# A change to a kernel

A Trainium2 kernel in raw Bass. Each change is traced through the code before it is run; then its result is given, and at the end why.

## The inputs

From the reference program:

~~~python
kernel_name = 'mk_vit_tower_cls_d1_tok_img1024_r4_669928'
~~~

The reference program's inputs, by name, type and shape:

~~~text
x: float32 [32, 256, 256, 1]
cls_tok: float32 [1, 1, 256]
L0_tok_Wa: float32 [1024, 1]
L0_tok_ba: float32 [1]
L0_tok_Wd1: float32 [3072, 3]
L0_tok_bd1: float32 [3]
L0_tok_Wd2: float32 [12288, 3]
L0_tok_bd2: float32 [3]
L0_tok_Wd3: float32 [49152, 3]
L0_tok_bd3: float32 [3]
L0_attn_R: float32 [256, 256]
L0_ffn_gate_w: float32 [8, 256]
L0_ffn_ln_gamma: float32 [256]
L0_ffn_ln_beta: float32 [256]
L0_ffn_fc1s: float32 [8, 1024, 256]
L0_ffn_b1s: float32 [8, 1024]
L0_ffn_fc2s: float32 [8, 256, 1024]
L0_ffn_b2s: float32 [8, 256]
~~~

## The kernel

This version passes the check below. Parts that the changes do not touch are left out, as marked.

~~~python
from contextlib import ExitStack
import concourse.bass as bass
from concourse import mybir
ALU = mybir.AluOpType
ACT = mybir.ActivationFunctionType
AX_X = mybir.AxisListType.X
F32 = mybir.dt.float32
F32R = mybir.dt.float32r
BF16 = mybir.dt.bfloat16
F16 = mybir.dt.float16
I32 = mybir.dt.int32
P = 128
NB = 32
# ... lines 14 to 16 left out
NT = 257
NE = 8
NF = 1024
KTOK = NB * NT // NE
NJ = 10
CG = 8
# ... lines 23 to 30 left out
ROUNDS = 12
# ... lines 32 to 40 left out
def build_program(nc, x, cls_tok, Wa, ba, Wd1, bd1, Wd2, bd2, Wd3, bd3, R, gate_w, gate_wT, gamma, beta,
                  fc1T, b1, fc2T, b2, b2T, const, out, debug=None):
    ctx = ExitStack()
    with ctx:
        def sb(name, shape, dt=F32):
            return ctx.enter_context(nc.sbuf_tensor(name, shape, dt))
        def sem(name):
            return ctx.enter_context(nc.semaphore(name))
        rows = nc.dram_tensor("rows", [NB * NT, DG], F32).ap()
        out_rows = out.rearrange("b t d -> (b t) d")
        bank = [ctx.enter_context(nc.psum_tensor(f"bank{i}", [P, 512], F32)) for i in range(8)]
        Zb, Hb, Tb, Rb, Sb, Pb, Ab0, Ab1 = bank
# ... lines 53 to 55 left out
        Lb = [bank[0], bank[1], bank[6]]
        RB = [{1: [bank[3 * h + k][:, 0:384] for k in range(3)], 3: [bank[3 * h + k][:, 384:480] for k in range(3)],
               2: [bank[6][:, 0:192], bank[6][:, 192:384], bank[7][:, 0:192]]} for h in range(NH)]
        RA = [bank[3 * h][:, 480:512] for h in range(NH)]
        C = sb("C", [P, NCONST])
        def cst(name):
            return C[:, CONST[name][0]:CONST[name][1]]
        ident = cst("ident")
# ... lines 64 to 66 left out
        gam = sb("gam", [P, 2])
        bet = sb("bet", [P, 2])
# ... lines 69 to 77 left out
        V = sb("V", [P, 2, NT])
        ge = sb("ge", [P, 2, NT])
        eq = sb("eq", [P, 2, NT])
        sc = sb("sc", [P, 2, NT])
        one = sb("one", [P, NT])
# ... lines 83 to 87 left out
        Tf = sb("Tf", [P, 2])
# ... lines 89 to 95 left out
        mm2 = sb("mm2", [P, 2])
        cgt = sb("cgt", [P, 2])
        need = sb("need", [P, 2])
        tot = sb("tot", [P, 2])
        beg = sb("beg", [P, 2])
        fin = sb("fin", [P, 2])
        begM = sb("begM", [P, 5, 2])
        finM = sb("finM", [P, 5, 2])
        TB = sb("TB", [P, 2, NT + 3], BF16)
# ... lines 105 to 111 stand in the diff
        rowf = sb("rowf", [P, 9])
        idx = [sb(f"idx{i}", [P, 9], I32) for i in range(2)]
        sidx = [sb(f"sidx{i}", [P, 9], I32) for i in range(2)]
        b2b = [sb(f"b2b{i}", [P, D]) for i in range(2)]
        ot = [sb(f"ot{i}", [P, D]) for i in range(2)]
        bn0 = sb("bn0", [P, NH, 6])
# ... lines 118 to 122 left out
        sgn = [bank[0][:, 0:NT], bank[6][:, 0:NT], bank[7][:, 0:NT], jk[:, :]]
        levelp = bank[5][:, 0:5 * ROUNDS + 3]
        phase = ExitStack()
        def sb(name, shape, dt=F32):
            return phase.enter_context(nc.sbuf_tensor(name, shape, dt))
# ... lines 128 to 158 left out
        ET = [sb(f"ET{i}", [P, 2, NT]) for i in range(2)]
        GT = [sb(f"GT{i}", [P, 2, NE + NT]) for i in range(2)]
# ... lines 161 to 196 left out
        yT = [[ctx.enter_context(nc.sbuf_tensor(f"y{'hl'[i]}{p}", [P, 2, 384], F32R)) for i in range(2)]
# ... lines 198 to 201 left out
        names = """ld_const ld_x0 ld_x1 ld_x2 ld_x3 ld_par ld_band0 ld_band1 ld_band2 ld_band3 ld_bias ld_cls cvt wp wp_part wp_v rep lg_mm lg_m lg_r z_mm z_c z_e bw_t bw_c w8_mm w8 wide
# ... lines 203 to 205 left out
            gt_c gt_t gt_v vt_st vsp_t vsp levels v_set thr0 thr1 tc by_v0 by_v1 by_a0 by_a1 pass0 pass1 next0 next1 try0 try1 tlo0 tlo1 tf0 tf1 tk_c tk_mm oh_begun oh_first
            ohd smm smc ixc ixd wld0 wld1 bld0 bld1 whi wlo0 wlo1 hhi hlo yhi yr gat00 gat01 gat02 gat10 gat11 gat12 yt_t yt hmm hact om oadd omul omt oev obk scat0 scat1 scat2 idc""".split()
        s = {n: sem(n) for n in names}
        def after(eng, name, count):
            if not isinstance(count, int) or count > 0:
                eng.wait_ge(s[name], count)
# ... lines 212 to 215 left out
        W0, W1 = NE + 129, NE + NT
# ... lines 217 to 226 left out
        def spread_blocks(ops, m):
            blocks = OB[:, bass.ds(m.n, 1), :].rearrange("p b (g k) -> p (b g) k", k=CG)
            wide = [P, LEAF, P // CG, CG]
            return ops.tensor_tensor(OP[m.p].rearrange("p g (r k) -> p g r k", k=CG),
                                     blocks.unsqueeze(2).to_broadcast(wide),
                                     cst("blocks").rearrange("p (r k) -> p r k", k=CG).unsqueeze(1).to_broadcast(wide),
# ... lines 233 to 241 left out
                for k in range(UNROLL):
                    emit(*images(i, k, False))
            for k in range(TAIL, NB + LAG):
                emit(*images(0, k, True))
        class Job:
# ... lines 247 to 258 stand in the diff
        OT_AT, OB_AT = (2, 4, 6), (3, 5, 7)
        TURN_AT, HIGH_AT, LOW_AT, BACK_AT = 3, 4, 5, 6
        WHIGH_AT = (1, 3)
        def flat(weights, half):
            return weights[:, :, :].rearrange("p a b -> p (a b)")[:, half * NF:(half + 1) * NF]
# ... lines 264 to 270 left out
        def back_bank(t):
            return bank[4 + t % 2][:, 0:D] if t < 8 else bank[4][:, D:2 * D]
        def jobs(eng, emit):
            def one(el, k):
                if isinstance(el, int) and el == 0 and k < 3:
# ... lines 276 to 280 left out
                last = isinstance(el, int) and el == 3
                emit(Job(el, k - 1) if k or not isinstance(el, int) or el else None, Job(el, k),
                     Job(el, k + 1) if not last or k < 5 else None,
                     [(Job(el, f), t) for f, t in tiles if not last])
            for k in range(6):
                one(0, k)
            with eng.Fori(1, 3) as el:
                for k in range(6):
                    one(el, k)
            for k in range(6):
                one(3, k)
# ... lines 292 to 294 left out
        def _(sp):
# ... lines 296 to 303 left out
            for q in range(4):
                part = slice((q // 2) * HB * CG, (q // 2 + 1) * HB * CG)
                sp.dma_start(XH[:, q % 2, :, part], xh[:, q % 2, :, part]).then_inc(s[f"ld_x{q}"], 16)
                if q == 1:
                    sp.dma_start(clsb[:, :], cls_tok.rearrange("a b d -> (a b) d").partition_broadcast(P)
                                 .rearrange("p a d -> p (a d)")).then_inc(s["ld_cls"], 16)
                    sp.dma_start(gwb[:, :, :], gate_w.unsqueeze(0).partition_broadcast(P)
# ... lines 311 to 314 left out
            sp.dma_start(gam[:, :], gamma).then_inc(s["ld_par"], 16)
            sp.dma_start(bet[:, :], beta).then_inc(s["ld_par"], 16)
# ... lines 317 to 326 left out
            def emit(_t, _nxt, _a, _b, _c, _d, _e, m):
                if m:
                    dst = out_img[bass.ds(m.n, 1), D:].rearrange("b (h p d) -> p (b h) d", h=NH, p=P)
                    sp.wait_ge(s["base"], m.n + 1)
                    sp.dma_start(dst, Bs[m.p][:, :, :]).then_inc(s[f"base_st{m.p}"], 16)
                    dst = rows_img[bass.ds(m.n, 1), DG:].rearrange("b (h p d) -> p (b h) d", h=NH, p=P)[:, :, 0:D]
                    sp.wait_ge(s["yp"], m.n + 1)
# ... lines 334 to 340 stand in the diff
                    sp.dma_start(raw[:, part], (fc1T, fc2T)[layer][bass.ds(e, 1), :, part].rearrange("e p c -> p (e c)"))\
                        .then_inc(s[f"wld{half}"], 16)
                if layer:
                    after(sp, "oadd", (q - 1) * 6)
                    sp.dma_start(b2b[eh][:, :], b2[bass.ds(e, 1), :].partition_broadcast(P).rearrange("p e d -> p (e d)"))\
# ... lines 346 to 355 left out
            with sp.Fori(1, 4) as el:
                for eh in range(2):
                    for layer in range(2):
                        weights(el, eh, layer)
# ... lines 360 to 362 left out
        def _(po):
            g = nc.gpsimd
            g.memset(mhalf[:, :], -0.5).then_inc(s["zero"], 1)
            g.iota(iot[:, :], [[1, KTOK]], base=0, channel_multiplier=0, allow_small_or_imprecise_dtypes=True)\
# ... lines 367 to 370 left out
            def columns(m):
                after(po, "xc", m.n)
                after(po, "z_done", m.n - 1)
                xv = XS[:, :, :, bass.ds(m.n, 1), :].rearrange("p h g b c -> p h g (b c)")
# ... lines 375 to 377 left out
                g.tensor_tensor(dst[:, :, 128:256].rearrange("p h (g c) -> p h g c", c=CG // 2), x0, x1, ALU.subtract)
                po.wait_ge(s["xc_l"], m.n + 1)
                g.tensor_tensor(dst[:, :, 0:64], L1[:, :, 0::2], L1[:, :, 1::2], ALU.add)
                g.tensor_tensor(dst[:, :, 64:128], L1[:, :, 0::2], L1[:, :, 1::2], ALU.subtract).then_inc(s["xc"], 1)
# ... lines 382 to 385 left out
            def emit(t, nxt, _a, b, _c, d, e, m):
                st = ST[t.p]
                if d:
                    po.wait_ge(s["eg_ev"], d.n + 1)
                    apart(po)
                    g.tensor_copy(TEG[:, bass.ds(d.n, 1), :, :].rearrange("p b h e -> p (b h) e"), Ex[d.r][:, :, D:DG])\
                        .then_inc(s["teg"], 1)
                if e:
                    po.wait_ge(s["u"], e.n + 1)
                    apart(po)
                    g.tensor_copy(TUG[:, bass.ds(e.n, 1), :, :].rearrange("p b h e -> p (b h) e"), U[e.p][:, :, D:DG])\
# ... lines 397 to 415 left out
                g.tensor_copy(TST[:, bass.ds(t.n, 1), :].rearrange("p b k -> p (b k)"), st[:, :]).then_inc(s["tab"], 1)
# ... lines 417 to 436 left out
            def low(eh, q, layer, half):
                hi, lo = (w1s, w2s)[layer][eh]
                po.wait_ge(s["whi"], (q * 2 + layer) * 2 + half + 1)
                rest = g.tensor_tensor(flat(lo, half), raw[:, half * NF:(half + 1) * NF], flat(hi, half), ALU.subtract)
                rest.then_inc(s[f"wlo{half}"], 1)
            po.wait_ge(s["gt_v"], 2)
            for layer in range(2):
                for half in range(2):
                    po.wait_ge(s[f"wld{half}"], (layer + 1) * 16)
# ... lines 446 to 503 left out
        def _(act):
# ... lines 505 to 509 left out
            A = nc.scalar
# ... lines 511 to 516 left out
            def mix_exp(i):
                act.wait_ge(s["z_c"], 3 * i + 3)
                A.activation(z2[:, i, 1:NJ], z2[:, i, 1:NJ], ACT.Exp)
                A.activation(z2[:, i, 0:1], zz[:, i, 0:1], ACT.Exp, scale=-1.0).then_inc(s["z_e"], 1)
# ... lines 521 to 526 left out
            def base_rows(m, h):
                if h == 0:
                    after(act, f"base_st{m.p}", m.h * 16)
                half = A.activation(Bs[m.p][:, h, :], H1[m.r][:, h, :], ACT.Identity,
                                    bias=N6[1 - m.p][:, 2 + h:3 + h], scale=O1[1 - m.p][:, h:h + 1])
                if h == 1:
                    half.then_inc(s["base"], 1)
            def emit(t, _nxt, _a, b, c, d, _e, m):
                if isinstance(t.n, int) and t.n == EARLY + 8:
                    act.wait_ge(s["gt_c"], 6)
                    A.activation(GM[:, 0:EARLY, :, :], GL[:, 0:EARLY, :, :], ACT.Tanh).then_inc(s["gt_t"], 1)
                if isinstance(t.n, int) and t.n == 2:
                    act.wait_ge(s["cls_d"], 3)
                    A.activation(cgl[:, :], cgl[:, :], ACT.Tanh).then_inc(s["cls_a"], 1)
                if isinstance(t.n, int) and t.n == 3:
                    act.wait_ge(s["lg_mm"], 2)
                    mix_exp(1)
                if c:
                    after(act, "sm", c.n - 1)
                    act.wait_ge(s["et"], c.n + 1)
                    A.activation(ET[c.p][:, :, 1:NT], Tb[:, :].rearrange("p (c t) -> p c t", c=2), ACT.Copy)\
                        .then_inc(s["et_ev"], 1)
                if d:
# ... lines 550 to 553 left out
                    A.activation(Pr[d.p][:, 0:129], Sb[:, KEYS[0][0]:KEYS[0][1]], ACT.Exp, bias=nmx[d.p][:, 0:1],
                                 accum_out=rsm[d.p][:, 0:1])
                    A.activation(Pr[d.p][:, 129:386], Sb[:, KEYS[1][0]:KEYS[1][1]], ACT.Exp, bias=nmx[d.p][:, 1:2],
                                 accum_out=rsm[d.p][:, 1:2]).then_inc(s["pexp"], 1)
                old = t.back(LAG + 1) if not isinstance(t.n, int) or t.n > LAG else None
                if old:
                    base_rows(old, 0)
                if d:
                    after(act, "av", d.n - 1)
                    act.wait_ge(s["pt"], d.n + 1)
                    A.activation(PTS[d.p][:, :], Pb[:, 0:384], ACT.Copy).then_inc(s["pt_ev"], 1)
                if old:
                    base_rows(old, 1)
                if c:
                    act.wait_ge(s["er"], c.n + 1)
                    A.activation(GT[c.p][:, :, NE + 1:], Rb[:, :].rearrange("p (c t) -> p c t", c=2), ACT.Copy)\
                        .then_inc(s["er_ev"], 1)
                if b:
                    after(act, "av", b.n - 3)
                    act.wait_ge(s["nrm"], t.n + 1)
                    for h in range(NH):
                        last = A.activation(Ex[b.r][:, h, 0:D], hc[b.r][:, h, :], ACT.Identity,
                                            bias=N6[t.p][:, h:h + 1], scale=ST[t.p][:, 8 + h:9 + h])
                    last.then_inc(s["hcE"], 1)
                if m:
                    after(act, f"yp_st{m.p}", m.h * 16)
                    act.wait_ge(s["nrm"], t.n + 1)
                    for h in range(NH):
                        last = A.activation(Yp[m.p][:, h, :], H1[m.r][:, h, :], ACT.Identity,
                                            bias=N6[t.p][:, 4 + h:5 + h], scale=ST[t.p][:, 12 + h:13 + h])
                    last.then_inc(s["yp"], 1)
                if isinstance(t.n, int) and t.n == 4:
# ... lines 586 to 588 left out
                base_rows(Step(0, NB - 1), h)
            act.wait_ge(s["pt"], NB)
            act.wait_ge(s["pt_ev"], NB)
            A.activation(levelp, cst("levels"), ACT.Copy).then_inc(s["levels"], 1)
            def high(eh, q, layer, half):
                hi = (w1s, w2s)[layer][eh][0]
# ... lines 595 to 605 stand in the diff
            act.wait_ge(s["v_set"], 1)
            for r in range(ROUNDS):
                for eh in range(2):
                    after(act, f"try{eh}", r)
                    for j, k in enumerate((1, 3)):
                        tried = T4[eh][r % 2] if r else cst("levels")
                        with nc.allow_low_precision(reason="sums of 257 signs are exact in 16 bits"):
                            last = A.activation(sgn[2 * eh + j], V[:, eh, :], ACT.Sign, bias=tried[:, k:k + 1], scale=-1.0,
                                                accum_out=cna[eh][:, j:j + 1])
                    last.then_inc(s[f"by_a{eh}"], 1)
            def hidden(cur, f):
                n = cur.j * 8 + f + 1
                h = Lb[ring(cur, f)]
                act.wait_ge(s["hmm"], n)
                apart(act)
                A.activation(h[:, 0:cur.w], h[:, 0:cur.w], ACT.Gelu_apprx_tanh,
                             bias=b1s[:, bass.ds(cur.e, 1), f]).then_inc(s["hact"], 1)
                act.wait_ge(s["hact"], n)
                A.activation(hT[cur.p][0][:, f, 0:cur.w], h[:, 0:cur.w], ACT.Copy).then_inc(s["hhi"], 1)
            def weighed(prev, t):
# ... lines 626 to 634 left out
                A.activation(ob[t % 3][0:m, :], src, ACT.Copy,
                             scale=yg[prev.eh][0:m, t, bass.ds(prev.e + D, 1)]).then_inc(s["omul"], 1)
            def emit(prev, cur, nxt, _tiles):
                for f in SLICES:
                    if cur:
                        hidden(cur, f)
                    if cur and cur.q_next and cur.c != 1 and f in WHIGH_AT:
                        high(1 - cur.eh, cur.q + 1, cur.c // 2, WHIGH_AT.index(f))
# ... lines 643 to 653 left out
        def _(pe):
            T = nc.tensor
            pe.wait_ge(s["ld_const"], 16)
            def repeat(lv, h, out_, k):
                r = D >> lv + 1
                if lv == 3:
                    w, src = cst("rep3")[0:32, h * P:(h + 1) * P], slice(0, 32)
                else:
                    w, src = cst(f"rep{lv}")[h * r:(h + 1) * r, :], slice(h * r, (h + 1) * r)
# ... lines 663 to 728 left out
            def emit(t, _nxt, a, _b, c, d, _e, _m):
# ... lines 730 to 759 left out
                if d:
# ... lines 761 to 763 left out
                    for q, c0 in enumerate((1, 130, 258)):
                        last = T.transpose(Pb[:, q * P:(q + 1) * P], Pr[d.p][:, c0:c0 + P], ident)
# ... lines 766 to 771 left out
                if d:
                    after(pe, "u", d.n)
                    pe.wait_ge(s["pt_ev"], d.n + 1)
                    T.matmul(Ab[0][:, 0:DG], PTS[d.p][:, 0:P], Ex[d.r][:, 0, :], start=True, stop=True)
                    T.matmul(Ab[1][:, 0:DG], PTS[d.p][:, P:2 * P], Ex[d.r][:, 0, :], start=True, stop=False)
                    T.matmul(Ab[1][:, 0:DG], PTS[d.p][:, 2 * P:3 * P], Ex[d.r][:, 1, :], start=False, stop=True)\
                        .then_inc(s["av"], 1)
                if c:
                    after(pe, "pexp", c.n)
                    pe.wait_ge(s["er_ev"], c.n + 1)
                    for h, (c0, w) in enumerate(((0, W0), (W0, W1))):
                        for j in range(2):
                            T.matmul(Sb[:, c0:c0 + w], ET[c.p][:, j, 1 + h * P:1 + (h + 1) * P], GT[c.p][:, j, 0:w],
                                     start=(j == 0), stop=False)
                        last = T.matmul(Sb[:, c0 + w - P:c0 + w], identb[:, :], causalb[:, :], start=False, stop=True)
# ... lines 787 to 791 left out
            for h in range(NH):
                for eh in range(2):
                    q = 2 * h + eh
                    last = T.transpose(bank[0][:, q * P:(q + 1) * P],
                                       GV[:, h, eh, :, :].rearrange("p e b -> p (e b)"), ident)
            last.then_inc(s["vsp"], 1)
            for r in range(ROUNDS):
                for eh in range(2):
                    after(pe, f"pass{eh}", r - 1)
                    total = bank[1 + 2 * eh + r % 2]
                    T.matmul(total[:, 0:3], cst("same"), kcol[:, 0:3], start=True, stop=False)
                    pe.wait_ge(s[f"by_v{eh}"], r + 1)
                    T.matmul(total[:, 2:3], sameh[:, :], cnd[eh][:, 0:1], start=False, stop=False)
                    pe.wait_ge(s[f"by_a{eh}"], r + 1)
                    T.matmul(total[:, 0:2], samen[:, :], cna[eh][:, :], start=False, stop=True).then_inc(s[f"thr{eh}"], 1)
            for eh in range(2):
                pe.wait_ge(s[f"pass{eh}"], ROUNDS - 1)
                total = bank[1 + 2 * eh + ROUNDS % 2]
                T.matmul(total[:, 0:2], cst("same"), kcol[:, 2:4], start=True, stop=False)
                pe.wait_ge(s[f"by_v{eh}"], ROUNDS + 1)
# ... lines 812 to 822 stand in the diff
                if t == 0:
# ... lines 824 to 846 stand in the diff
            def token_term(prev, u, n):
                t, (f, i, k) = prev.t0 + u, TERMS[n]
                at = u * P
                if n == 0:
                    after(pe, "oadd", prev.q * 6 + t - 1)
# ... lines 852 to 855 left out
                mm = T.matmul(bank[4 + t % 2][:, 0:D], hT[prev.p][i][:, f, at:at + P], w2s[prev.eh][k][:, f, :],
# ... lines 857 to 859 left out
            def tail_term(prev, d, n):
# ... lines 861 to 865 left out
                mm = T.matmul(bank[4 + d][:, 0:TAIL_W], w2s[prev.eh][i][:, f, d * P:(d + 1) * P],
# ... lines 867 to 869 left out
            def tail_back(prev):
                pe.wait_ge(s["oev"], prev.q * 2 + 2)
                for d in range(2):
                    for t in range(prev.t0, prev.t1):
                        m, at = SLOTS[t], (t - prev.t0) * P
                        last = T.transpose(back_bank(t)[0:m, d * P:(d + 1) * P], oT[:, d, at:at + m], ident)
                last.then_inc(s["obk"], 1)
            def emit(prev, cur, nxt, tiles):
                if cur:
# ... lines 879 to 885 stand in the diff
                    if prev:
                        if prev.c == 0 and f == 0:
                            for half in range(2):
                                pe.wait_ge(s[f"wlo{half}"], prev.q * 2 + 2)
                        for u, n in second(prev, f):
                            (token_term if prev.c < 2 else tail_term)(prev, u, n)
                        if prev.c == 2 and f == BACK_AT:
                            tail_back(prev)
                    if nxt and f == TURN_AT:
# ... lines 895 to 900 stand in the diff
                if t == 5:
                    turn(Job(0, 0))
            jobs(pe, emit)
        @block.vector
        def _(dve):
# ... lines 906 to 908 left out
            v.tensor_scalar(sameh[:, :], cst("same"), 8.0, None, ALU.mult)
            v.tensor_scalar(samen[:, :], cst("same"), -4.0, None, ALU.mult)
            v.memset(kcol[:, 0:2], 4.0 * NT - 8.0 * (KTOK - 0.5) / NB)
            v.memset(kcol[:, 2:4], -8.0 * (KTOK - 0.5) / NB)
            v.tensor_copy(causalb[:, :], cst("causal")).then_inc(s["cvt"], 1)
            parts = [0]
            def weights_as_image(lv, h):
                B, sign = RB[h][lv], cst("sign")[:, lv - 1:lv]
                bs = bsum[h][lv]
                v.scalar_tensor_tensor(out=bs, in0=B[2], scalar=sign, in1=bs, op0=ALU.mult, op1=ALU.add)\
# ... lines 919 to 923 left out
                for q, op in ((0, ALU.add), (1, ALU.subtract)):
                    for u in range(1 << (lv - 1)):
                        last = v.scalar_tensor_tensor(out=dst[:, :, q, u, :], in0=B[0].rearrange("p (x j) -> p x j", j=3),
# ... lines 927 to 929 left out
            for h in range(NH):
# ... lines 931 to 933 left out
                v.tensor_copy(WP[:, h, :, 0:1].rearrange("p (x u) j -> p x (u j)", u=8),
                              RA[h].unsqueeze(2).to_broadcast([P, 32, 8]))
# ... lines 936 to 940 left out
            def link(ins):
                k[0] += 1
                ins.then_inc(s["cls_t2"], 1)
                dve.wait_ge(s["cls_t2"], k[0])
            s["cls_t2"] = sem("cls_chain")
            link(v.bn_stats(cbn[:, :], clsb[:, :]))
            link(v.bn_aggr(cst8[:, 0:2], cbn[:, :]))
# ... lines 948 to 950 left out
            link(v.tensor_scalar(CX[:, 0:D], clsb[:, :], cst8[:, 0:1], cst8[:, 3:4], ALU.subtract, ALU.mult))
            for e in range(NE):
                last = v.tensor_tensor_reduce(out=junk[:, :], in0=CX[:, 0:D], in1=gwb[:, e, :], scale=1.0, scalar=0.0,
                                              op0=ALU.mult, op1=ALU.add, accum_out=CX[:, D + e:D + e + 1])
                last = link(last)
            link(v.tensor_tensor(ch[:, 0:D], clsb[:, :], CX[:, 0:D], ALU.add))
# ... lines 957 to 995 left out
            def mix_in(i):
# ... lines 997 to 1001 left out
                v.tensor_tensor(three(z2[:, i, 1:NJ]), three(zz[:, i, 1:NJ]),
                                mx3[:, i, :].unsqueeze(2).to_broadcast([HB, 3, 3]), ALU.subtract).then_inc(s["z_c"], 1)
# ... lines 1004 to 1069 left out
            def emit(t, _nxt, a, _b, c, d, _e, _m):
# ... lines 1071 to 1092 left out
                if a:
# ... lines 1094 to 1098 left out
                    v.tensor_tensor(I1[:, :, 1::2], I2[:, :, :], Z[:, :, 64:128], ALU.subtract).then_inc(s["inv"], 1)
                    dve.wait_ge(s["inv"], a.n + 1)
                    v.tensor_tensor(hc[a.r][:, :, 0::2], I1[:, :, :], Z[:, :, 128:256], ALU.add)
                    v.tensor_tensor(hc[a.r][:, :, 1::2], I1[:, :, :], Z[:, :, 128:256], ALU.subtract).then_inc(s["q"], 1)
# ... lines 1103 to 1169 left out
            last = v.tensor_copy(V[:, :, 1:NT].rearrange("p a (h t) -> p a h t", h=NH),
                                 bank[0][:, :].rearrange("p (h a t) -> p a h t", h=NH, a=2))
# ... lines 1172 to 1177 left out
            def tries(r, eh):
                return T4[eh][r % 2] if r else cst("levels")
            def count(r, eh):
                after(dve, f"try{eh}", r)
                v.tensor_scalar(ge[:, eh, :], V[:, eh, :], tries(r, eh)[:, 2:3], None, ALU.is_ge, ALU.add,
                                accum_out=cnd[eh][:, 0:1]).then_inc(s[f"by_v{eh}"], 1)
# ... lines 1184 to 1186 left out
            def thresholds_passed(r, eh, n):
                dve.wait_ge(s[f"thr{eh}"], r + 1)
                v.tensor_scalar(pas[:, 0:n], bank[1 + 2 * eh + r % 2][:, 0:n], 0.0, None, ALU.is_ge, ALU.add,
                                accum_out=passed[eh][:, :]).then_inc(s[f"pass{eh}"], 1)
                dve.wait_ge(s[f"pass{eh}"], r + 1)
            def decide(r, eh):
                thresholds_passed(r, eh, 3)
                dve.wait_ge(s[f"next{eh}"], r + 1)
                v.scalar_tensor_tensor(out=T4[eh][(r + 1) % 2][:, :], in0=distance(r).to_broadcast([P, 4]),
                                       scalar=passed[eh][:, :], in1=N4[eh][:, :], op0=ALU.mult, op1=ALU.add)\
                    .then_inc(s[f"try{eh}"], 1)
            def last_places(eh):
# ... lines 1199 to 1206 left out
                for k in range(2):
                    last = v.tensor_scalar((ge, eq)[k][:, eh, :], V[:, eh, :], T2[eh][:, k:k + 1], None, ALU.is_ge, ALU.add,
                                           accum_out=cnd[eh][:, k:k + 1])
                last.then_inc(s[f"by_v{eh}"], 1)
            def found(eh):
                thresholds_passed(ROUNDS, eh, 2)
                v.scalar_tensor_tensor(out=Tf[:, eh:eh + 1], in0=levelp[:, 5 * ROUNDS + 2:5 * ROUNDS + 3],
                                       scalar=passed[eh][:, :], in1=Tl[:, eh:eh + 1], op0=ALU.mult, op1=ALU.add)\
                    .then_inc(s[f"tf{eh}"], 1)
# ... lines 1216 to 1218 left out
            for r in range(ROUNDS - 1):
                for eh in range(2):
                    decide(r, eh)
                    count(r + 1, eh)
            for eh in range(2):
# ... lines 1224 to 1274 stand in the diff
                if t == 0:
                    if not isinstance(job.q, int) or job.q > 1:
# ... lines 1277 to 1312 stand in the diff
                                hT[cur.p][0][:, f, 0:cur.w], ALU.subtract).then_inc(s["hlo"], 1)
            def with_bias(prev, t):
                m = SLOTS[t]
                if t == 0:
                    dve.wait_ge(s[f"bld{prev.eh}"], (prev.el + 1) * 16)
# ... lines 1318 to 1322 left out
                v.tensor_tensor(ot[t % 2][0:m, :], bank[4 + t % 2][0:m, 0:D], b2b[prev.eh][0:m, :], ALU.add)\
                    .then_inc(s["oadd"], 1)
            def tail_bias(prev, d):
# ... lines 1326 to 1329 left out
                v.tensor_scalar(oT[:, d, :], bank[4 + d][:, 0:TAIL_W], b2c[:, bass.ds(prev.e, 1), d], None,
                                ALU.add).then_inc(s["oev"], 1)
            def emit(prev, cur, nxt, tiles):
                for f in SLICES:
                    if cur:
                        low_hidden(cur, f)
# ... lines 1336 to 1338 left out
                            with_bias(prev, prev.t0 + u)
                        elif u < 2:
                            tail_bias(prev, u)
                    if nxt and f == TURN_AT:
                        scaled(nxt)
                    if nxt and f == LOW_AT:
# ... lines 1345 to 1350 stand in the diff
            for t in range(3):
                place(Job(0, 0), t)
            one_hot(Job(0, 0), 3 * P, KTOK, "ohu", "ohd")
            for t in range(3, 9):
# ... lines 1355 to 1361 stand in the diff
    import numpy as np
    c = np.zeros((P, NCONST), np.float32)
    def put(name, a):
        c[:a.shape[0], CONST[name][0]:CONST[name][1]] = a
    put("ident", np.eye(P))
# ... lines 1367 to 1380 left out
    same = own[:, None] == own[None, :]
    put("same", same)
    put("before", same & (img[:, None] < img[None, :]))
    put("causal", np.where(q[None, :] <= q[:, None], 0.0, MASKED))
    put("sign", np.stack([1.0 - 2.0 * ((q >> (lv - 1)) & 1) for lv in (1, 2, 3)], 1))
    put("slot", q[:, None] + P * np.arange(9)[None, :])
    put("batch", img[:, None])
# ... lines 1388 to 1393 left out
    for g in range(LEAF):
        for p in range(P):
# ... lines 1396 to 1404 left out
            row = haar[p, 0:CG]
            mixed[j, :, g, :] += (1 / 8, 1 / 8, 1 / 4, 1 / 2)[g] * scale[p] * np.outer(row, row)
# ... lines 1407 to 1412 left out
    put("owner", own[:, None] == np.arange(5)[None, :])
# ... lines 1414 to 1451 left out
~~~

## The check

Each version is built for the chip and then run in the instruction-level simulator with its race detector on. The run must end, and the outputs must be finite and agree with the reference within bounds. A version can fail by a data race, a semaphore race, a deadlock, NaN or inf, wrong values, a read of memory that it has not written, or a refusal by the build. The simulator fills memory that was never written with NaN and refuses most reads of bytes that still belong to an earlier tile.

## Change 1, to the kernel above

~~~diff
--- before.py
+++ after.py
@@ -105,7 +105,6 @@
         iot = sb("iot", [P, KTOK])
         ohu = sb("ohu", [P, KTOK], BF16)
         oh = sb("oh", [P, KTOK], BF16)
-        SM = sb("SM", [P, 9, 3])
         rk = sb("rk", [P, 9])
         pos = sb("pos", [P, 9])
         jk = sb("jk", [P, NT], BF16)
@@ -247,12 +246,15 @@
             def __init__(self, el, k):
                 self.k, self.el, self.eh, self.c = k % 6, el + k // 6, k // 3 % 2, k % 3
                 self.q, self.j, self.p = self.el * 2 + self.eh, el * 6 + k, k % 2
-                self.e = self.el + 4 * self.eh
+                self.e = self.q
+                self.half, self.group = (self.q // 4, self.q % 4) if isinstance(self.q, int) else (1, self.q - 4)
                 self.q_next = not (isinstance(self.q, int) and self.q == NE - 1)
                 self.t0, self.t1 = CHUNKS[self.c]
                 self.w = sum(SLOTS[self.t0:self.t1])
         def place_bank(job, t):
             return bank[6 + t % 2] if isinstance(job.q, int) and job.q == 0 else bank[7]
+        def OTHERS(job):
+            return job and isinstance(job.j, int) and job.j == 3
         SLICES = range(NF // P)
         CUT = {3: (11, 22, 32, 42, 52, 62, 72, 72), 2: (10, 20, 30, 40, 48, 48, 48, 48)}
         TERMS = [(f, i, k) for f in SLICES for i, k in PARTS]
@@ -334,7 +336,7 @@
                     sp.dma_start(dst, Yp[m.p][:, :, :]).then_inc(s[f"yp_st{m.p}"], 16)
             steps(sp, emit)
             def weights(el, eh, layer):
-                q, e = el * 2 + eh, el + 4 * eh
+                q = e = el * 2 + eh
                 for half in range(2):
                     part = slice(half * NF, (half + 1) * NF)
                     after(sp, f"wlo{half}", q * 2 + layer)
@@ -595,11 +597,10 @@
                 act.wait_ge(s[f"wld{half}"], (q * 2 + layer + 1) * 16)
                 A.activation(flat(hi, half), raw[:, half * NF:(half + 1) * NF], ACT.Copy).then_inc(s["whi"], 1)
             def high_rows(job):
-                act.wait_ge(s["yr"], job.j + 1)
                 after(act, "hmm", (job.j - 1) * 8)
                 for d in range(2):
-                    last = A.activation(yT[job.p][0][:, d, 0:job.w], bank[2 + d][:, 0:job.w], ACT.Copy)
-                last.then_inc(s["yhi"], 1)
+                    act.wait_ge(s["yr"], job.j * 2 + d + 1)
+                    A.activation(yT[job.p][0][:, d, 0:job.w], bank[2 + d][:, 0:job.w], ACT.Copy).then_inc(s["yhi"], 1)
             act.wait_ge(s["gt_c"], 12)
             A.activation(GM[:, EARLY:NB, :, :], GL[:, EARLY:NB, :, :], ACT.Tanh).then_inc(s["gt_t"], 1)
             A.activation(gelu0[:, :], GM[:, 0, 0, 0:1], ACT.Gelu_apprx_tanh)
@@ -812,11 +813,15 @@
                 T.matmul(total[:, 0:2], sameh[:, :], cnd[eh][:, :], start=False, stop=True).then_inc(s[f"thr{eh}"], 1)
             for eh in range(2):
                 pe.wait_ge(s[f"pass{eh}"], ROUNDS + 1)
-            pe.wait_ge(s["tk_c"], 1)
-            T.matmul(bank[2][:, 0:2], cst("same"), cgt[:, :], start=True, stop=True)
-            T.matmul(bank[3][:, 0:2], cst("before"), tot[:, :], start=True, stop=True).then_inc(s["tk_mm"], 1)
-            pe.wait_ge(s["tk_c"], 2)
-            T.matmul(bank[4][:, 0:2], cst("before"), tot[:, :], start=True, stop=True).then_inc(s["tk_mm"], 1)
+            def asked(half, total):
+                pe.wait_ge(s["tk_c"], 2 * half + 1)
+                T.matmul(total[:, 0:1], cst("same"), cgt[:, half:half + 1], start=True, stop=True)
+                T.matmul(total[:, 1:2], cst("before"), tot[:, half:half + 1], start=True, stop=True).then_inc(s["tk_mm"], 1)
+            def begun(half, total):
+                pe.wait_ge(s["tk_c"], 2 * half + 2)
+                T.matmul(total[:, 2:3], cst("before"), tot[:, half:half + 1], start=True, stop=True).then_inc(s["tk_mm"], 1)
+            asked(0, bank[2])
+            begun(0, bank[2])
             def place(job, t):
                 n, m = job.q * 9 + t, SLOTS[t]
                 split = isinstance(job.q, int) and job.q == 0
@@ -824,23 +829,27 @@
                     pe.wait_ge(s["oh_first" if split else "ohd"], job.q + 1)
                 if t == 3 and split:
                     pe.wait_ge(s["ohd"], 1)
+                if t == 0 and isinstance(job.q, int) and job.q == 3:
+                    pe.wait_ge(s["tc"], 2)
                 after(pe, "smc", n - 1 if isinstance(job.q, int) and job.q == 0 else n)
-                T.matmul(place_bank(job, t)[0:m, 0:NT + 3], oh[:, t * P:t * P + m], TB[:, job.eh, :], start=True,
+                T.matmul(place_bank(job, t)[0:m, 0:NT + 3], oh[:, t * P:t * P + m], TB[:, job.half, :], start=True,
                          stop=True).then_inc(s["smm"], 1)
             def turn(job):
-                after(pe, "yt", job.j)
+                after(pe, "yt", job.j * 2)
                 pe.wait_ge(s[f"gat{job.eh}{job.c}"], 48 * (job.el + 1))
                 for d in range(2):
                     for t in range(job.t0, job.t1):
                         m, at = SLOTS[t], (t - job.t0) * P
                         last = T.transpose(bank[2 + d][:, at:at + m], yg[job.eh][0:m, t, d * P:(d + 1) * P],
                                            ident[0:m, 0:m])
-                last.then_inc(s["yt_t"], 1)
+                    last.then_inc(s["yt_t"], 1)
             def first(cur, f):
                 after(pe, "hlo", cur.j * 8 + f - 2)
                 if f == 2 and isinstance(cur.j, int) and cur.j == 0:
                     pe.wait_ge(s["smc"], 9)
                 for n, (d, i, k) in enumerate((d, i, k) for d in range(2) for i, k in PARTS):
+                    if f == 0 and n % 3 == 0:
+                        pe.wait_ge(s["yt"], cur.j * 2 + d + 1)
                     last = T.matmul(Lb[ring(cur, f)][:, 0:cur.w], w1s[cur.eh][i][:, d, f * P:(f + 1) * P],
                                     yT[cur.p][k][:, d, 0:cur.w], start=(n == 0), stop=(n == 5))
                 last.then_inc(s["hmm"], 1)
@@ -879,7 +888,6 @@
                     if cur.c == 0:
                         for half in range(2):
                             pe.wait_ge(s[f"wlo{half}"], cur.q * 2 + 1)
-                    pe.wait_ge(s["yt"], cur.j + 1)
                 for f in SLICES:
                     if cur:
                         first(cur, f)
@@ -895,6 +903,11 @@
                         turn(nxt)
                     for tile in spread(tiles, f, 8):
                         place(*tile)
+                    if OTHERS(cur):
+                        if f == 1:
+                            asked(1, bank[7])
+                        if f == 5:
+                            begun(1, bank[7])
             pe.wait_ge(s["tc"], 1)
             for t in range(9):
                 place(Job(0, 0), t)
@@ -1224,51 +1237,58 @@
                 last_places(eh)
             for eh in range(2):
                 found(eh)
-            for eh in range(2):
-                dve.wait_ge(s[f"tf{eh}"], 1)
-            for eh in range(2):
-                v.tensor_scalar(ge[:, eh, :], V[:, eh, :], Tf[:, eh:eh + 1], None, ALU.is_gt, ALU.add,
-                                accum_out=cgt[:, eh:eh + 1])
-                last = v.tensor_scalar(eq[:, eh, :], V[:, eh, :], Tf[:, eh:eh + 1], None, ALU.is_equal, ALU.add,
-                                       accum_out=tot[:, eh:eh + 1])
-            last.then_inc(s["tk_c"], 1)
-            dve.wait_ge(s["tk_c"], 1)
-            for eh in range(2):
-                last = v.tensor_tensor_scan(sc[:, eh, :], one[:, :], eq[:, eh, :], 0.0, ALU.mult, ALU.add)
-            dve.wait_ge(s["tk_mm"], 1)
-            v.tensor_scalar(need[:, :], bank[2][:, 0:2], -1.0, float(KTOK), ALU.mult, ALU.add)
-            link(v.tensor_copy(mm2[:, :], bank[3][:, 0:2]))
-            link(v.tensor_tensor(need[:, :], need[:, :], mm2[:, :], ALU.subtract))
-            for eh in range(2):
-                last = v.scalar_tensor_tensor(out=eq[:, eh, :], in0=sc[:, eh, :], scalar=need[:, eh:eh + 1],
-                                              in1=eq[:, eh, :], op0=ALU.is_le, op1=ALU.mult)
-            link(last)
-            link(v.tensor_tensor(ge[:, :, :], ge[:, :, :], eq[:, :, :], ALU.add))
-            for eh in range(2):
-                last = v.tensor_tensor_scan(sc[:, eh, :], one[:, :], ge[:, eh, :], 0.0, ALU.mult, ALU.add)
-            link(last)
-            v.tensor_copy(tot[:, :], sc[:, :, NT - 1]).then_inc(s["tk_c"], 1)
-            v.tensor_tensor(TB[:, :, 0:NT], sc[:, :, :], ge[:, :, :], ALU.subtract)
-            v.tensor_copy(TB[:, :, NT:NT + 1], cst("batch").unsqueeze(1).to_broadcast([P, 2, 1]))
-            dve.wait_ge(s["tk_mm"], 2)
-            link(v.tensor_scalar(beg[:, :], bank[4][:, 0:2], 1.0, None, ALU.mult))
-            v.tensor_tensor(fin[:, :], beg[:, :], tot[:, :], ALU.add)
-            link(v.tensor_copy(TB[:, :, NT + 1], beg[:, :]))
-            link(v.tensor_copy(mm2[:, :], TB[:, :, NT + 1]))
-            link(v.tensor_tensor(TB[:, :, NT + 2], beg[:, :], mm2[:, :], ALU.subtract))
-            for e in range(2):
-                last = v.tensor_tensor((begM, finM)[e][:, :, :], (beg, fin)[e][:, :].unsqueeze(1).to_broadcast([P, 5, 2]),
-                                       cst("owner").unsqueeze(2).to_broadcast([P, 5, 2]), ALU.mult)
-            last.then_inc(s["tc"], 1)
-            dve.wait_ge(s["tc"], 1)
+            def above(half):
+                dve.wait_ge(s[f"tf{half}"], 1)
+                v.tensor_scalar(ge[:, half, :], V[:, half, :], Tf[:, half:half + 1], None, ALU.is_gt, ALU.add,
+                                accum_out=cgt[:, half:half + 1])
+                v.tensor_scalar(eq[:, half, :], V[:, half, :], Tf[:, half:half + 1], None, ALU.is_equal, ALU.add,
+                                accum_out=tot[:, half:half + 1]).then_inc(s["tk_c"], 1)
+            def ranked_at(half):
+                dve.wait_ge(s["tk_c"], 2 * half + 1)
+                link(v.tensor_tensor_scan(sc[:, half, :], one[:, :], eq[:, half, :], 0.0, ALU.mult, ALU.add))
+            def taken(half, total):
+                h = slice(half, half + 1)
+                dve.wait_ge(s["tk_mm"], 2 * half + 1)
+                v.tensor_scalar(need[:, h], total[:, 0:1], -1.0, float(KTOK), ALU.mult, ALU.add)
+                link(v.tensor_copy(mm2[:, h], total[:, 1:2]))
+                link(v.tensor_tensor(need[:, h], need[:, h], mm2[:, h], ALU.subtract))
+                link(v.scalar_tensor_tensor(out=eq[:, half, :], in0=sc[:, half, :], scalar=need[:, h],
+                                            in1=eq[:, half, :], op0=ALU.is_le, op1=ALU.mult))
+                link(v.tensor_tensor(ge[:, half, :], ge[:, half, :], eq[:, half, :], ALU.add))
+            def ranked(half):
+                link(v.tensor_tensor_scan(sc[:, half, :], one[:, :], ge[:, half, :], 0.0, ALU.mult, ALU.add))
+                v.tensor_copy(tot[:, half:half + 1], sc[:, half, NT - 1:NT]).then_inc(s["tk_c"], 1)
+            def slots(half):
+                v.tensor_tensor(TB[:, half, 0:NT], sc[:, half, :], ge[:, half, :], ALU.subtract)
+                v.tensor_copy(TB[:, half, NT:NT + 1], cst("batch"))
+            def slots_of_images(half, total):
+                h, n = slice(half, half + 1), slice(NT + 1, NT + 2)
+                dve.wait_ge(s["tk_c"], 2 * half + 2)
+                dve.wait_ge(s["tk_mm"], 2 * half + 2)
+                v.tensor_tensor(fin[:, h], total[:, 2:3], tot[:, h], ALU.add)
+                v.tensor_copy(beg[:, h], total[:, 2:3])
+                link(v.tensor_copy(TB[:, half, n], total[:, 2:3]))
+                link(v.tensor_copy(mm2[:, h], TB[:, half, n]))
+                v.tensor_tensor(TB[:, half, NT + 2:NT + 3], beg[:, h], mm2[:, h], ALU.subtract)
+                for e in range(2):
+                    last = v.tensor_tensor((begM, finM)[e][:, :, half], (beg, fin)[e][:, h].to_broadcast([P, 5]),
+                                           cst("owner"), ALU.mult)
+                last.then_inc(s["tc"], 1)
+                dve.wait_ge(s["tc"], half + 1)
+            above(0)
+            ranked_at(0)
+            taken(0, bank[2])
+            ranked(0)
+            slots(0)
+            slots_of_images(0, bank[2])
             s["ohu"] = sem("slots_begun")
             s["row"] = sem("row_chain")
             def one_hot(job, c0=0, c1=KTOK, begun="ohu", done="ohd"):
                 after(dve, "smm", job.q * 9)
-                v.tensor_scalar(ohu[:, c0:c1], iot[:, c0:c1], begM[:, bass.ds(job.el, 1), job.eh], None, ALU.is_ge)\
+                v.tensor_scalar(ohu[:, c0:c1], iot[:, c0:c1], begM[:, bass.ds(job.group, 1), job.half], None, ALU.is_ge)\
                     .then_inc(s[begun], 1)
                 dve.wait_ge(s[begun], job.q + 1)
-                v.scalar_tensor_tensor(out=oh[:, c0:c1], in0=iot[:, c0:c1], scalar=finM[:, bass.ds(job.el, 1), job.eh],
+                v.scalar_tensor_tensor(out=oh[:, c0:c1], in0=iot[:, c0:c1], scalar=finM[:, bass.ds(job.group, 1), job.half],
                                        in1=ohu[:, c0:c1], op0=ALU.is_lt, op1=ALU.mult).then_inc(s[done], 1)
             def place(job, t):
                 m, n = SLOTS[t], job.q * 9 + t
@@ -1277,36 +1297,30 @@
                         for c in range(3):
                             dve.wait_ge(s[f"gat{job.eh}{c}"], 48 * job.el)
                         dve.wait_ge(s["idc"], job.q - 1)
-                r0 = n * 3
                 B = place_bank(job, t)
                 dve.wait_ge(s["smm"], n + 1)
-                v.tensor_copy(SM[0:m, t, :], B[0:m, NT:NT + 3]).then_inc(s["row"], 1)
-                dve.wait_ge(s["row"], r0 + 1)
-                v.tensor_scalar(rk[0:m, t:t + 1], cst("slot")[0:m, t:t + 1], SM[0:m, t, 1:2], SM[0:m, t, 2:3],
-                                ALU.subtract, ALU.subtract).then_inc(s["row"], 1)
-                dve.wait_ge(s["row"], r0 + 2)
+                v.tensor_scalar(rk[0:m, t:t + 1], cst("slot")[0:m, t:t + 1], B[0:m, NT + 1:NT + 2], B[0:m, NT + 2:NT + 3],
+                                ALU.subtract, ALU.subtract)
+                v.tensor_scalar(rowf[0:m, t:t + 1], B[0:m, NT:NT + 1], float(NT), -1.0, ALU.mult, ALU.add)\
+                    .then_inc(s["row"], 1)
+                dve.wait_ge(s["row"], n + 1)
                 v.tensor_scalar(jk[0:m, :], B[0:m, 0:NT], rk[0:m, t:t + 1], None, ALU.is_le, ALU.add,
                                 accum_out=pos[0:m, t:t + 1]).then_inc(s["smc"], 1)
-                v.tensor_scalar(rowf[0:m, t:t + 1], SM[0:m, t, 0:1], float(NT), -1.0, ALU.mult, ALU.add)\
-                    .then_inc(s["row"], 1)
                 dve.wait_ge(s["smc"], n + 1)
-                dve.wait_ge(s["row"], r0 + 3)
                 v.tensor_scalar(idx[job.eh][0:m, t:t + 1], pos[0:m, t:t + 1], rowf[0:m, t:t + 1], None, ALU.add)\
                     .then_inc(s["ixd"], 1)
                 if t == 8 and job.q_next:
                     one_hot(Job(job.el, job.eh * 3 + 3))
             def scaled(job):
-                dve.wait_ge(s["yt_t"], job.j + 1)
                 for d in range(2):
-                    last = v.tensor_scalar(bank[2 + d][:, 0:job.w], bank[2 + d][:, 0:job.w], gam[:, d:d + 1],
-                                           bet[:, d:d + 1], ALU.mult, ALU.add)
-                last.then_inc(s["yr"], 1)
+                    dve.wait_ge(s["yt_t"], job.j * 2 + d + 1)
+                    v.tensor_scalar(bank[2 + d][:, 0:job.w], bank[2 + d][:, 0:job.w], gam[:, d:d + 1],
+                                    bet[:, d:d + 1], ALU.mult, ALU.add).then_inc(s["yr"], 1)
             def low_rows(job):
-                dve.wait_ge(s["yhi"], job.j + 1)
                 for d in range(2):
-                    last = v.tensor_tensor(yT[job.p][1][:, d, 0:job.w], bank[2 + d][:, 0:job.w],
-                                           yT[job.p][0][:, d, 0:job.w], ALU.subtract)
-                last.then_inc(s["yt"], 1)
+                    dve.wait_ge(s["yhi"], job.j * 2 + d + 1)
+                    v.tensor_tensor(yT[job.p][1][:, d, 0:job.w], bank[2 + d][:, 0:job.w],
+                                    yT[job.p][0][:, d, 0:job.w], ALU.subtract).then_inc(s["yt"], 1)
             def low_hidden(cur, f):
                 dve.wait_ge(s["hhi"], cur.j * 8 + f + 1)
                 v.tensor_tensor(hT[cur.p][1][:, f, 0:cur.w], Lb[ring(cur, f)][:, 0:cur.w],
@@ -1345,6 +1359,19 @@
                         low_rows(nxt)
                     for tile in spread(tiles, f, 8):
                         place(*tile)
+                    if OTHERS(cur):
+                        if f == 0:
+                            above(1)
+                        if f == 1:
+                            ranked_at(1)
+                        if f == 2:
+                            taken(1, bank[7])
+                        if f == 4:
+                            ranked(1)
+                        if f == 6:
+                            slots(1)
+                        if f == 7:
+                            slots_of_images(1, bank[7])
             dve.wait_ge(s["ld_par"], 112)
             dve.wait_ge(s["zero"], 2)
             one_hot(Job(0, 0), 0, 3 * P, "oh_begun", "oh_first")
@@ -1355,7 +1382,6 @@
                 place(Job(0, 0), t)
                 if t == 5:
                     scaled(Job(0, 0))
-                if t == 6:
                     low_rows(Job(0, 0))
             jobs(dve, emit)
 def constants():
~~~

### Trace

1. Hunks in order.
- `SM` is dropped.
- `Job.e` becomes `q`; `half` and `group` are added, and `OTHERS` is true at `j == 3`.
- The SP weight index becomes `q`.
- `high_rows` waits `yr` and increments `yhi` per `d`.
- On PE, `asked`/`begun` replace the joint matmuls: bank 2 for half 0, bank 7 for half 1. `place` reads `TB[:, job.half]` and gains a `tc >= 2` wait. `turn` increments `yt_t` per `d`, and `first` waits `yt` per `d`. `asked(1)` and `begun(1)` sit at f 1 and 5.
- On DVE, the selection is split per half (`tk_c`, `tk_mm`, `tc`), and `one_hot` uses group/half. `place` reads PSUM scalars and counts `row` once per tile. `scaled` and `low_rows` go per `d`, half 1 is worked inside j=3, and `low_rows(Job(0,0))` moves to t=5.

2. Expert mapping. The old scheme was e = el + 4*eh with column `el` of half `eh`. The new one for q=3 gives half 0, group 3, e=3; q=4 gives half 1, group 0, e=4. In both, the pair (e//4, e%4) selects the same owner column, so each expert keeps its own slots. Weights, `b1s`, `b2b`, `b2c` and the gate column all use e=q. The order of experts changes, but the printed indices agree.

3. Symbolic q always gives `half = 1`. Is that wrong for q=2,3 inside `Fori(1, 3)`? Only placed jobs use half/group. The last el places nothing and 7 experts follow q=0, so el=1 and el=2 must place 4..7, and el=0 must place 1, 2, 3 with integer q. Placed q=4 gives group 0. After q=7 the symbolic `one_hot` uses q=8, group 4; `begM` is `[P, 5, 2]`, so index 4 is inside.

4. `tk_c` counts: `above(0)` 1, `ranked(0)` 2, `above(1)` 3, `ranked(1)` 4. `asked` waits 1 and 3, `begun` 2 and 4. `tk_mm` counts 1, 2, 3, 4; `taken` waits 1 and 3, `slots_of_images` 2 and 4. Each wait meets the right producer.

5. Bank 2 for half 0. The threshold totals used banks 1 to 4, and PE has waited `pass{eh} >= ROUNDS + 1` for both halves. Column 2 is written by `begun(0)` only after `tk_c >= 2`, which follows `taken(0)` reading columns 0 and 1. The second `start=True` clears bits, not data, so column 0 stays. `turn(Job(0,0))` writes bank 2 after PE waited `tc >= 1`, which follows all reads of column 2.

6. DVE chains for half 0. `need` is followed by a linked copy on the strict FIFO queue before it is read. `eq`, `ge` and `sc` are linked. `tot` is covered by `dve.wait_ge(s["tk_c"], 2 * half + 2)`. `beg` and `fin` precede linked copies. `mm2` and the bf16 high part are linked, preserving the high/low split. `begM[:, :, half]` is [P,5], matching the broadcast and `owner`.

7. `place` on DVE uses `B[0:m, NT + 1:NT + 2]` and `NT + 2` as scalars. The PSUM page of the Trainium skill allows VectorE one tensor input from PSUM and says pointer scalars do not count. Here in0 is SBUF `slot`, and both pointers are fp32. `rk`, then `rowf` with `row` n+1, then the wait, then `jk` reads `rk`: ordered. `smc` comes on the last read of B, so PE's overwrite follows `rk` and `rowf` too. The count is 9 per expert, matching n+1, and `SM` has no remaining printed reader.

8. Per-`d` handshakes. For job 0: `yt_t` 1,2; `yr` 1,2; `yhi` 1,2; `yt` 1,2. For job j the waits are j*2+d+1. `turn` waits `yt` j*2, meaning both halves of job j-1 are out of banks 2 and 3. `first` at n=0 waits j*2+1 and at n=3 waits j*2+2, before the d=1 operands. Later slices follow on the same queue. PE writing bank 3 while DVE scales bank 2 touches different banks. `high_rows` keeps `hmm` at (j-1)*8, protecting the `yT[p]` of j-2.

9. `low_rows` at t=5: can it block? It needs `yhi` from ACT, which needs `yr` from the `scaled` just before, and that needs `turn` after PE's tile 5. `high_rows` waits only `yr` and `hmm`, nothing from DVE's tile 6. ACT's surrounding prologue is left out.

10. Half 1 in j=3. DVE f=0 issues `above(1)`; PE f=1 `asked(1, bank[7])` waits `tk_c` 3; DVE f=2 `taken` waits `tk_mm` 3; DVE f=4 `ranked`; PE f=5 `begun` waits 4; DVE f=7 waits `tk_mm` 4. PE `first` at f waits only `hlo` f-2, so at f=5 it needs DVE f=3. `turn`/`scaled` at f=3 and `tail_back` at f=6 do not cross these waits in the printed lines. No cycle arises from these alone. `V`, `ge`, `eq`, `sc` and `Tf` are allocated before `phase`, so they stay live.

11. Do placements meet bank 7 in j=3? PE has `if t == 0 and ... job.q == 3: pe.wait_ge(s["tc"], 2)`. If q=3, t=0 were spread into j=3 by f=5, PE would stop before `begun(1)` and `tc` would never reach 2: a deadlock. If q=2 tiles were there, they could overwrite the totals. The tile lists (276 to 280) and `spread` are left out. el=0 must hold q=1,2,3, and its k<3 has a special case that plausibly takes q=1 and q=2. Whether k=3 holds q=3 tiles is not printed, so this stays unproved.

12. If j=3 holds no tiles, bank 7 is free: `above(1)` follows every earlier DVE tile, so `tk_c` 3 orders `asked(1)` after their reads. The q=3 tile then waits `tc` 2, which follows the last read of `total[:, 2:3]`. `TB[:, 1]` is written while PE reads only `TB[:, 0]`, and the `one_hot` of q=4 comes after q=3's last tile, after `tc` 2.

13. Weighing: no printed line shows a fault. The riskiest access is bank 7 as scratch during j=3. It is closed on one side by `pe.wait_ge(s["tk_c"], 2 * half + 1)` and on the other by the `tc >= 2` wait, provided the unseen schedule keeps q=3 out of j=3. Expected is a pass; the alternative is a deadlock at that wait.

Verdict before the run: it passes the check (chance of passing: 66 in 100).

### Result

The version passed the check. It also gave the right result on a Trainium2 chip.

## Why change 1 passed

A near version failed with a data race:

~~~text
PsumBankConflict: PSUM bank conflict (core 0): PE WRITE(bank7) and the earlier DVE READ(bank7) both use PSUM bank 7, partitions 0-31, and nothing orders them: the earlier instruction is DVE instruction #1147 and engine PE is only synchronized with DVE instructions through #1144.
Prior Instruction I-9362 : DVE TensorCopy out=[dt.bfloat16@TB_set+518:[[520, 128], [1, 1]]] in=[dt.float32@bank7_set+2:[[512, 128], [1, 1]]]  update:S[cls_chain]++1
[cut]
~~~

From that version to this one:

~~~diff
--- before.py
+++ after.py
@@ -830,4 +830,6 @@
                 if t == 3 and split:
                     pe.wait_ge(s["ohd"], 1)
+                if t == 0 and isinstance(job.q, int) and job.q == 3:
+                    pe.wait_ge(s["tc"], 2)
                 after(pe, "smc", n - 1 if isinstance(job.q, int) and job.q == 0 else n)
                 T.matmul(place_bank(job, t)[0:m, 0:NT + 3], oh[:, t * P:t * P + m], TB[:, job.half, :], start=True,
~~~

The riskiest place is bank 7, which holds half 1's column totals during j=3 and also receives the placement matmuls of later experts. Before the q=3 placement, the other waits in PE's `place` are `ohd` at 4 and `smc` at 27. Both are met by DVE work done with the q=2 tiles, before `above(1)`, so neither covers `slots_of_images(1, bank[7])`. The line that closes this is `pe.wait_ge(s["tc"], 2)`: the second `tc` increment comes after the last DVE read of `total[:, 2:3]`.

The near version differs only by lacking that wait. Its message names a DVE TensorCopy from bank 7, column 2, to `TB_set+518`. With 260 columns per half, 260 + `NT + 1` (258) = 518, so the read is `link(v.tensor_copy(TB[:, half, n], total[:, 2:3]))` for half 1. The PE write is likely the q=3, t=0 matmul in `place`; the message does not print it. PE had synchronized only through #1144, and the read is #1147.

The rule is in the message and the skill's PSUM page: accesses by two engines to one bank and quadrant must be ordered, whatever the columns. The same wait also orders that matmul after the two earlier column-2 reads, into `fin` and `beg`. The version with the wait also gave the right result on the chip.

The trace in hindsight. The forecast was right. Step 12 decided it, naming the `tc` wait as what keeps q=3's tile behind the last read of `total[:, 2:3]`.

Step 10 is false in "at f=5 it needs DVE f=3": the wait is `hlo` at `cur.j * 8 + 3`, which low-hidden slices 0, 1 and 2 meet, so DVE f=2 is needed. The no-cycle conclusion stands.

Steps 11, 12 and 13 rested on the left-out tile lists, and step 9 left ACT's prologue open. The pass settles that q=3's first tile does not block `begun(1)` and that the move of `low_rows` to t=5 does not hang.

To carry over. When a PSUM bank shared with another stage is borrowed as scratch, check that the next writer on another engine waits for a count raised after the last scratch read. Waits on that writer's own operands may be met before the scratch use begins.
